# Embedding lookup of the sixteen smallest tables moved from indirect DMA to one-hot matmuls, with fields reordered and the wrap copy moved to ScalarE

A Trainium2 kernel in raw Bass, reviewed for correctness before it was run.

## The reference

~~~python
import numpy as np
import jax
import jax.numpy as jnp
def _softmax(x, axis=-1):
    return jax.nn.softmax(x, axis=axis)
def _gelu(x):
    return jax.nn.gelu(x, approximate=True)
def _silu(x):
    return jax.nn.silu(x)
def _sigmoid(x):
    return jax.nn.sigmoid(x)
def _layernorm(x, axis=-1, eps=1e-05):
    m = jnp.mean(x, axis=axis, keepdims=True)
    v = jnp.var(x, axis=axis, keepdims=True)
    return (x - m) / jnp.sqrt(v + eps)
def _scatter_add(tgt, idx, src, axis=0):
    return tgt.at[idx].add(src)
def _segment_sum(src, seg, n):
    return jax.ops.segment_sum(src, seg, n)
kernel_name = 'mk_dlrm_tower_d1_rec_r8_8823ed'
def setup_inputs(seed: int=0):
    np.random.seed(seed)
    _w = jnp.asarray
    def _rec_inputs():
        import jax
        import jax.numpy as jnp
        _tk = jax.random.key(seed)
        dense_ctx = jax.random.normal(jax.random.fold_in(_tk, 190), (2048, 16), jnp.float32)
        ids = jnp.stack([jax.random.randint(jax.random.fold_in(_tk, 200 + f), (2048,), 0, v, jnp.int32) for f, v in enumerate([12500, 1000, 1250, 1000, 1000, 12500, 1250, 125000, 125000, 12500, 12500, 1000, 1250, 125000, 1250, 125000, 1250, 125000, 1000, 1250, 1250, 1250, 1250, 1000, 1000, 1250, 12500, 125000, 12500, 125000, 125000, 125000])], axis=1)
        tbl_0 = 0.05 * jax.random.normal(jax.random.fold_in(_tk, 500 + 0), (12500, 16), jnp.float32)
        tbl_1 = 0.05 * jax.random.normal(jax.random.fold_in(_tk, 500 + 1), (1000, 16), jnp.float32)
        tbl_2 = 0.05 * jax.random.normal(jax.random.fold_in(_tk, 500 + 2), (1250, 16), jnp.float32)
        tbl_3 = 0.05 * jax.random.normal(jax.random.fold_in(_tk, 500 + 3), (1000, 16), jnp.float32)
        tbl_4 = 0.05 * jax.random.normal(jax.random.fold_in(_tk, 500 + 4), (1000, 16), jnp.float32)
        tbl_5 = 0.05 * jax.random.normal(jax.random.fold_in(_tk, 500 + 5), (12500, 16), jnp.float32)
        tbl_6 = 0.05 * jax.random.normal(jax.random.fold_in(_tk, 500 + 6), (1250, 16), jnp.float32)
        tbl_7 = 0.05 * jax.random.normal(jax.random.fold_in(_tk, 500 + 7), (125000, 16), jnp.float32)
        tbl_8 = 0.05 * jax.random.normal(jax.random.fold_in(_tk, 500 + 8), (125000, 16), jnp.float32)
        tbl_9 = 0.05 * jax.random.normal(jax.random.fold_in(_tk, 500 + 9), (12500, 16), jnp.float32)
        tbl_10 = 0.05 * jax.random.normal(jax.random.fold_in(_tk, 500 + 10), (12500, 16), jnp.float32)
        tbl_11 = 0.05 * jax.random.normal(jax.random.fold_in(_tk, 500 + 11), (1000, 16), jnp.float32)
        tbl_12 = 0.05 * jax.random.normal(jax.random.fold_in(_tk, 500 + 12), (1250, 16), jnp.float32)
        tbl_13 = 0.05 * jax.random.normal(jax.random.fold_in(_tk, 500 + 13), (125000, 16), jnp.float32)
        tbl_14 = 0.05 * jax.random.normal(jax.random.fold_in(_tk, 500 + 14), (1250, 16), jnp.float32)
        tbl_15 = 0.05 * jax.random.normal(jax.random.fold_in(_tk, 500 + 15), (125000, 16), jnp.float32)
        tbl_16 = 0.05 * jax.random.normal(jax.random.fold_in(_tk, 500 + 16), (1250, 16), jnp.float32)
        tbl_17 = 0.05 * jax.random.normal(jax.random.fold_in(_tk, 500 + 17), (125000, 16), jnp.float32)
        tbl_18 = 0.05 * jax.random.normal(jax.random.fold_in(_tk, 500 + 18), (1000, 16), jnp.float32)
        tbl_19 = 0.05 * jax.random.normal(jax.random.fold_in(_tk, 500 + 19), (1250, 16), jnp.float32)
        tbl_20 = 0.05 * jax.random.normal(jax.random.fold_in(_tk, 500 + 20), (1250, 16), jnp.float32)
        tbl_21 = 0.05 * jax.random.normal(jax.random.fold_in(_tk, 500 + 21), (1250, 16), jnp.float32)
        tbl_22 = 0.05 * jax.random.normal(jax.random.fold_in(_tk, 500 + 22), (1250, 16), jnp.float32)
        tbl_23 = 0.05 * jax.random.normal(jax.random.fold_in(_tk, 500 + 23), (1000, 16), jnp.float32)
        tbl_24 = 0.05 * jax.random.normal(jax.random.fold_in(_tk, 500 + 24), (1000, 16), jnp.float32)
        tbl_25 = 0.05 * jax.random.normal(jax.random.fold_in(_tk, 500 + 25), (1250, 16), jnp.float32)
        tbl_26 = 0.05 * jax.random.normal(jax.random.fold_in(_tk, 500 + 26), (12500, 16), jnp.float32)
        tbl_27 = 0.05 * jax.random.normal(jax.random.fold_in(_tk, 500 + 27), (125000, 16), jnp.float32)
        tbl_28 = 0.05 * jax.random.normal(jax.random.fold_in(_tk, 500 + 28), (12500, 16), jnp.float32)
        tbl_29 = 0.05 * jax.random.normal(jax.random.fold_in(_tk, 500 + 29), (125000, 16), jnp.float32)
        tbl_30 = 0.05 * jax.random.normal(jax.random.fold_in(_tk, 500 + 30), (125000, 16), jnp.float32)
        tbl_31 = 0.05 * jax.random.normal(jax.random.fold_in(_tk, 500 + 31), (125000, 16), jnp.float32)
        _rk = jax.random.fold_in(_tk, 7)
        W_top1 = 0.0441942 * jax.random.normal(jax.random.fold_in(_tk, 801), (512, 512), jnp.float32)
        W_top2 = 0.0441942 * jax.random.normal(jax.random.fold_in(_tk, 802), (512, 256), jnp.float32)
        W_top3 = 0.0625 * jax.random.normal(jax.random.fold_in(_tk, 803), (256, 1), jnp.float32)
        b_top1 = jnp.zeros((512,), jnp.float32)
        b_top2 = jnp.zeros((256,), jnp.float32)
        return (dense_ctx, ids, tbl_0, tbl_1, tbl_2, tbl_3, tbl_4, tbl_5, tbl_6, tbl_7, tbl_8, tbl_9, tbl_10, tbl_11, tbl_12, tbl_13, tbl_14, tbl_15, tbl_16, tbl_17, tbl_18, tbl_19, tbl_20, tbl_21, tbl_22, tbl_23, tbl_24, tbl_25, tbl_26, tbl_27, tbl_28, tbl_29, tbl_30, tbl_31, W_top1, b_top1, W_top2, b_top2, W_top3)
    dense_ctx, ids, tbl_0, tbl_1, tbl_2, tbl_3, tbl_4, tbl_5, tbl_6, tbl_7, tbl_8, tbl_9, tbl_10, tbl_11, tbl_12, tbl_13, tbl_14, tbl_15, tbl_16, tbl_17, tbl_18, tbl_19, tbl_20, tbl_21, tbl_22, tbl_23, tbl_24, tbl_25, tbl_26, tbl_27, tbl_28, tbl_29, tbl_30, tbl_31, W_top1, b_top1, W_top2, b_top2, W_top3 = _rec_inputs()
    def _L0_rec_setup():
        import jax, jax.numpy as jnp
        import numpy as np
        def _pair_indices(num_fields: int):
            row, col = ([], [])
            for i in range(num_fields - 1):
                for j in range(i + 1, num_fields):
                    row.append(i)
                    col.append(j)
            return (np.asarray(row, dtype=np.int32), np.asarray(col, dtype=np.int32))
        key = jax.random.key(seed)
        B, F, D = (2048, 32, 16)
        x = jax.random.normal(key, (B, F, D), dtype=jnp.float32)
        return {'x': x}
    _L0_rec_all = _L0_rec_setup()
    _L0_rec_in = {k: v for k, v in _L0_rec_all.items() if k in ()}
    del _L0_rec_all
    return {'dense_ctx': dense_ctx, 'ids': ids, 'tbl_0': tbl_0, 'tbl_1': tbl_1, 'tbl_2': tbl_2, 'tbl_3': tbl_3, 'tbl_4': tbl_4, 'tbl_5': tbl_5, 'tbl_6': tbl_6, 'tbl_7': tbl_7, 'tbl_8': tbl_8, 'tbl_9': tbl_9, 'tbl_10': tbl_10, 'tbl_11': tbl_11, 'tbl_12': tbl_12, 'tbl_13': tbl_13, 'tbl_14': tbl_14, 'tbl_15': tbl_15, 'tbl_16': tbl_16, 'tbl_17': tbl_17, 'tbl_18': tbl_18, 'tbl_19': tbl_19, 'tbl_20': tbl_20, 'tbl_21': tbl_21, 'tbl_22': tbl_22, 'tbl_23': tbl_23, 'tbl_24': tbl_24, 'tbl_25': tbl_25, 'tbl_26': tbl_26, 'tbl_27': tbl_27, 'tbl_28': tbl_28, 'tbl_29': tbl_29, 'tbl_30': tbl_30, 'tbl_31': tbl_31, 'W_top1': W_top1, 'b_top1': b_top1, 'W_top2': W_top2, 'b_top2': b_top2, 'W_top3': W_top3}
def reference(dense_ctx, ids, tbl_0, tbl_1, tbl_2, tbl_3, tbl_4, tbl_5, tbl_6, tbl_7, tbl_8, tbl_9, tbl_10, tbl_11, tbl_12, tbl_13, tbl_14, tbl_15, tbl_16, tbl_17, tbl_18, tbl_19, tbl_20, tbl_21, tbl_22, tbl_23, tbl_24, tbl_25, tbl_26, tbl_27, tbl_28, tbl_29, tbl_30, tbl_31, W_top1, b_top1, W_top2, b_top2, W_top3):
    import jax
    import jax.numpy as jnp
    def _L0_rec_ref(x):
        import jax, jax.numpy as jnp
        import numpy as np
        def _pair_indices(num_fields: int):
            row, col = ([], [])
            for i in range(num_fields - 1):
                for j in range(i + 1, num_fields):
                    row.append(i)
                    col.append(j)
            return (np.asarray(row, dtype=np.int32), np.asarray(col, dtype=np.int32))
        num_fields = x.shape[1]
        row, col = _pair_indices(num_fields)
        return jnp.sum(x[:, row, :] * x[:, col, :], axis=2)
    e = jnp.stack([tbl_0[ids[:, 0]], tbl_1[ids[:, 1]], tbl_2[ids[:, 2]], tbl_3[ids[:, 3]], tbl_4[ids[:, 4]], tbl_5[ids[:, 5]], tbl_6[ids[:, 6]], tbl_7[ids[:, 7]], tbl_8[ids[:, 8]], tbl_9[ids[:, 9]], tbl_10[ids[:, 10]], tbl_11[ids[:, 11]], tbl_12[ids[:, 12]], tbl_13[ids[:, 13]], tbl_14[ids[:, 14]], tbl_15[ids[:, 15]], tbl_16[ids[:, 16]], tbl_17[ids[:, 17]], tbl_18[ids[:, 18]], tbl_19[ids[:, 19]], tbl_20[ids[:, 20]], tbl_21[ids[:, 21]], tbl_22[ids[:, 22]], tbl_23[ids[:, 23]], tbl_24[ids[:, 24]], tbl_25[ids[:, 25]], tbl_26[ids[:, 26]], tbl_27[ids[:, 27]], tbl_28[ids[:, 28]], tbl_29[ids[:, 29]], tbl_30[ids[:, 30]], tbl_31[ids[:, 31]]], axis=1)
    z = _L0_rec_ref(e)
    z = z.reshape(z.shape[0], -1)
    h = jnp.concatenate([z, dense_ctx], axis=1)
    h = jnp.maximum(h @ W_top1 + b_top1, 0.0)
    h = jnp.maximum(h @ W_top2 + b_top2, 0.0)
    y = h @ W_top3
    return y
_drawn_inputs = setup_inputs
def setup_inputs(seed=0):
    import zlib
    import numpy as np
    out = dict(_drawn_inputs(seed))
    spreads = {'b_top1': (0.0, 0.1), 'b_top2': (0.0, 0.1)}
    factors = {'tbl_0': 5.13,
     'tbl_1': 4.794,
     'tbl_2': 4.543,
     'tbl_3': 4.594,
     'tbl_4': 3.864,
     'tbl_5': 4.949,
     'tbl_6': 4.526,
     'tbl_7': 4.033,
     'tbl_8': 4.548,
     'tbl_9': 4.489,
     'tbl_10': 4.592,
     'tbl_11': 4.315,
     'tbl_12': 4.014,
     'tbl_13': 4.257,
     'tbl_14': 4.562,
     'tbl_15': 4.513,
     'tbl_16': 4.159,
     'tbl_17': 4.793,
     'tbl_18': 4.109,
     'tbl_19': 4.501,
     'tbl_20': 4.148,
     'tbl_21': 4.351,
     'tbl_22': 4.544,
     'tbl_23': 4.689,
     'tbl_24': 4.824,
     'tbl_25': 4.17,
     'tbl_26': 4.571,
     'tbl_27': 4.422,
     'tbl_28': 4.644,
     'tbl_29': 4.452,
     'tbl_30': 4.512,
     'tbl_31': 5.047}
    for name, (base, spread) in spreads.items():
        noise = np.random.default_rng([zlib.crc32(name.encode()), seed]).standard_normal(out[name].shape)
        drawn = base * np.exp(spread * noise) if base else spread * noise
        out[name] = jnp.asarray(drawn.astype(out[name].dtype))
    for name, factor in factors.items():
        out[name] = (out[name] * factor).astype(out[name].dtype)
    return out
~~~

## The kernel before

This version passed the check below.

~~~python
from contextlib import ExitStack
import concourse.bass as bass
from concourse import mybir
P = 128
B, F, D = 2048, 32, 16
N_DENSE, H1, H2 = 16, 512, 256
N_PAIRS = F * (F - 1) // 2
TILES = B // P
SLOTS = 8
WRAP = F // 2
CHUNK = P // F
CHUNKS = (N_PAIRS + N_DENSE) // P
LAST = N_PAIRS - (CHUNKS - 1) * P
GROUP = 2
GROUPS = TILES // GROUP
GB = GROUP * P
F32 = mybir.dt.float32
I32 = mybir.dt.int32
ALU = mybir.AluOpType
ACT = mybir.ActivationFunctionType
AX = mybir.AxisListType
FIELDS = list(range(F))
def mlp_input_rows():
    rows = []
    for k in range(1, F // 2 + 1):
        for i in range(F if k < F // 2 else F // 2):
            a, b = sorted((FIELDS[i], FIELDS[(i + k) % F]))
            rows.append(a * (2 * F - a - 1) // 2 + b - a - 1)
    return rows + list(range(N_PAIRS, N_PAIRS + N_DENSE))
def dlrm_tower(nc, dense, ids, w1_rows, tables, w1, b1, w2, b2, w3, out):
    with ExitStack() as ctx:
        def sb(name, shape, dt=F32):
            return ctx.enter_context(nc.sbuf_tensor(name, shape, dt))
        def sem(name):
            return ctx.enter_context(nc.semaphore(name))
        emb = sb("emb", [P, SLOTS, (F + WRAP) * D])
        idx = sb("idx", [P, TILES, F], I32)
        prod = sb("prod", [P, CHUNKS, P * D])
        z_last = sb("z_last", [P, 2, P])
        zT = sb("zT", [P, 2, CHUNKS, GB])
        h1T = sb("h1T", [P, H1 // P, GB])
        h2T = sb("h2T", [P, H2 // P, GB])
        y = sb("y", [1, B])
        w1_sb = sb("w1_sb", [P, CHUNKS, H1])
        w2_sb = sb("w2_sb", [P, H1 // P, H2])
        w3_sb = sb("w3_sb", [P, H2 // P])
        b1_sb = sb("b1_sb", [P, H1 // P])
        b2_sb = sb("b2_sb", [P, H2 // P])
        rows_sb = sb("rows_sb", [P, CHUNKS], I32)
        ident = sb("ident", [P, P])
        bank = ctx.enter_context(nc.psum_tensor("bank", [P, 8, 512], F32))
        Z_BANK, H1_BANK, H2_BANK, Y_BANK = 0, 2, 4, 6
        ids_loaded = sem("ids_loaded")
        rows_loaded = sem("rows_loaded")
        w1_loaded = sem("w1_loaded")
        w_loaded = sem("w_loaded")
        dense_loaded = [sem(f"dense_loaded{i}") for i in range(2)]
        ident_zeroed = sem("ident_zeroed")
        ident_ready = sem("ident_ready")
        gathered = [sem(f"gathered{i}") for i in range(SLOTS)]
        wrapped = sem("wrapped")
        prod_ready = sem("prod_ready")
        turned = sem("turned")
        last_prod = sem("last_prod")
        z_last_ready = sem("z_last_ready")
        z_copied = sem("z_copied")
        h1_ready = sem("h1_ready")
        h1_done = sem("h1_done")
        h2_ready = sem("h2_ready")
        h2_done = sem("h2_done")
        y_ready = sem("y_ready")
        y_copied = sem("y_copied")
        stored = sem("stored")
        dense_v = dense.rearrange("(t p) m -> p t m", p=P)
        def tile_turned(t):
            return (CHUNKS - 1) * (t + 2)
        block = ctx.enter_context(nc.Block())
        @block.sync
        def _(sp):
            sp.dma_start(idx[:], ids.rearrange("(t p) f -> p t f", p=P)).then_inc(ids_loaded, 16)
            sp.dma_start(rows_sb[:], w1_rows).then_inc(rows_loaded, 16)
            for t in range(2):
                sp.dma_start(z_last[:, t, LAST:P], dense_v[:, t, :]).then_inc(dense_loaded[t], 16)
            sp.dma_start(w2_sb[:], w2.rearrange("(c p) n -> p c n", p=P)).then_inc(w_loaded, 16)
            sp.dma_start(w3_sb[:], w3).then_inc(w_loaded, 16)
            sp.dma_start(b1_sb[:], b1).then_inc(w_loaded, 16)
            sp.dma_start(b2_sb[:], b2).then_inc(w_loaded, 16)
            with sp.Fori(1, TILES // 2) as j:
                for s in range(2):
                    sp.wait_ge(turned, tile_turned(2 * j + s - 2))
                    sp.dma_start(z_last[:, s, LAST:P], dense_v[:, bass.ds(2 * j + s, 1), :]
                                 ).then_inc(dense_loaded[s], 16)
            sp.wait_ge(y_copied, GROUPS)
            sp.dma_start(out.rearrange("b o -> o b"), y[:]).then_inc(stored, 16)
            sp.wait_ge(stored, 16)
        @block.gpsimd
        def _(pool):
            nc.gpsimd.memset(ident[:], 0.0).then_inc(ident_zeroed, 1)
            pool.wait_ge(ident_zeroed, 1)
            nc.gpsimd.affine_select(out=ident[:], in_=ident[:], compare_op=ALU.not_equal, fill=1.0, base=0,
                                    pattern=[[-1, P]], channel_multiplier=1).then_inc(ident_ready, 1)
            pool.wait_ge(ids_loaded, 16)
            def gather(t, s):
                if t >= SLOTS:
                    pool.wait_ge(prod_ready, 3 * (t - SLOTS + 1))
                for pos, f in enumerate(FIELDS):
                    nc.gpsimd.indirect_dma_start(
                        emb[:, s, pos * D:(pos + 1) * D], None, tables[f],
                        bass.IndirectOffsetOnAxis(ap=idx[:, t, f:f + 1], axis=0)).then_inc(gathered[s], 16)
            for t in range(TILES):
                gather(t, t % SLOTS)
                if t == 0:
                    pool.wait_ge(rows_loaded, 16)
                    for c in range(CHUNKS):
                        nc.gpsimd.indirect_dma_start(
                            w1_sb[:, c, :], None, w1,
                            bass.IndirectOffsetOnAxis(ap=rows_sb[:, c:c + 1], axis=0)).then_inc(w1_loaded, 16)
        @block.vector
        def _(dve):
            nc.vector.memset(y[:, 1:2], 0.0).then_inc(turned, CHUNKS - 1)
            nc.vector.memset(y[:, 2:3], 0.0).then_inc(z_copied, 2)
            nc.vector.memset(y[:, 3:4], 0.0).then_inc(h1_done, 2)
            def products(s, c):
                k0 = 1 + c * CHUNK
                ks = CHUNK if c < CHUNKS - 1 else CHUNK - 1
                e = emb[:, s, 0:F * D].unsqueeze(1).to_broadcast([P, ks, F * D])
                e2 = windows(s, k0, ks)
                return nc.vector.tensor_tensor(
                    prod[:, c, 0:ks * F * D].rearrange("p (k x) -> p k x", k=ks), e, e2, ALU.mult)
            def windows(s, k0, ks):
                w = emb[:, s, k0 * D:k0 * D + F * D]
                w = w.unsqueeze(1).to_broadcast([P, ks, F * D])
                ap = [list(x) for x in w.ap]
                ap[1][0] = D
                return bass.AP(tensor=w.tensor, offset=w.offset, ap=ap)
            with dve.Fori(0, TILES // SLOTS) as half:
                for s in range(SLOTS):
                    t = half * SLOTS + s
                    dve.wait_ge(gathered[s], (half + 1) * 16 * F)
                    nc.vector.tensor_copy(emb[:, s, F * D:], emb[:, s, 0:WRAP * D]).then_inc(wrapped, 1)
                    dve.wait_ge(wrapped, t + 1)
                    products(s, CHUNKS - 1)
                    half_way = (CHUNK - 1) * F * D
                    nc.vector.tensor_tensor(prod[:, CHUNKS - 1, half_way:LAST * D], emb[:, s, 0:F * D // 2],
                                            emb[:, s, F * D // 2:F * D], ALU.mult).then_inc(last_prod, 1)
                    dve.wait_ge(turned, 3 * t + 1)
                    products(s, 0).then_inc(prod_ready, 1)
                    dve.wait_ge(last_prod, t + 1)
                    nc.vector.tensor_reduce(z_last[:, s % 2, 0:LAST],
                                            prod[:, CHUNKS - 1, 0:LAST * D].rearrange("p (a d) -> p a d", d=D),
                                            AX.X, ALU.add).then_inc(z_last_ready, 1)
                    dve.wait_ge(turned, 3 * t + 2)
                    products(s, 1).then_inc(prod_ready, 1)
                    dve.wait_ge(turned, 3 * t + 3)
                    products(s, 2).then_inc(prod_ready, 1)
        @block.tensor
        def _(pe):
            def sum_chunk(t, s, c):
                pe.wait_ge(prod_ready, 3 * t + c + 1)
                v = prod[:, c, :].rearrange("p (a d) -> p d a", d=D)
                for d in range(D):
                    mm = nc.tensor.matmul(bank[:, Z_BANK + s % 2, c * P:(c + 1) * P], v[:, d, :], ident[:],
                                          start=(d == 0), stop=(d == D - 1), is_transpose=True)
                mm.then_inc(turned, 1)
            def turn_last(t, s):
                pe.wait_ge(z_last_ready, t + 1)
                pe.wait_ge(dense_loaded[s % 2], (t - s % 2) * 8 + 16)
                c = CHUNKS - 1
                nc.tensor.matmul(bank[:, Z_BANK + s % 2, c * P:(c + 1) * P], z_last[:, s % 2, :], ident[:],
                                 start=True, stop=True, is_transpose=True)
            def layer1(g, half, n):
                pe.wait_ge(h1_done, 4 * g + n + 1)
                for c in range(CHUNKS):
                    mm = nc.tensor.matmul(bank[:, H1_BANK + n % 2, 0:GB], w1_sb[:, c, n * P:(n + 1) * P],
                                          zT[:, half, c, :], start=(c == 0), stop=(c == CHUNKS - 1))
                mm.then_inc(h1_ready, 1)
            def layer2(g, m):
                if m == 0:
                    pe.wait_ge(h1_done, 4 * g + 4 + 2)
                for c in range(H1 // P):
                    mm = nc.tensor.matmul(bank[:, H2_BANK + m, 0:GB], w2_sb[:, c, m * P:(m + 1) * P],
                                          h1T[:, c, :], start=(c == 0), stop=(c == H1 // P - 1))
                mm.then_inc(h2_ready, 1)
            def layer3(g):
                pe.wait_ge(h2_done, 2 * g + 2)
                for c in range(H2 // P):
                    mm = nc.tensor.matmul(bank[0:1, Y_BANK, 0:GB], w3_sb[:, c:c + 1],
                                          h2T[:, c, :], start=(c == 0), stop=(c == H2 // P - 1))
                mm.then_inc(y_ready, 1)
            def group(g, half, mlp):
                prev = 1 - half
                t = 2 * g
                pe.wait_ge(z_copied, t + 1)
                sum_chunk(t, 0, 0)
                if mlp:
                    pe.wait_ge(z_copied, t + 2)
                    layer1(g - 1, prev, 0)
                turn_last(t, 0)
                sum_chunk(t, 0, 1)
                if mlp:
                    layer1(g - 1, prev, 1)
                sum_chunk(t, 0, 2)
                if mlp:
                    layer1(g - 1, prev, 2)
                pe.wait_ge(z_copied, t + 2)
                sum_chunk(t + 1, 1, 0)
                if mlp:
                    layer1(g - 1, prev, 3)
                turn_last(t + 1, 1)
                sum_chunk(t + 1, 1, 1)
                if mlp:
                    layer2(g - 1, 0)
                    layer2(g - 1, 1)
                sum_chunk(t + 1, 1, 2)
                if mlp:
                    layer3(g - 1)
            pe.wait_ge(ident_ready, 1)
            group(0, 0, False)
            pe.wait_ge(w1_loaded, 16 * CHUNKS)
            pe.wait_ge(w_loaded, 64)
            with pe.Fori(0, GROUPS // 2 - 1) as j:
                group(2 * j + 1, 1, True)
                group(2 * j + 2, 0, True)
            group(GROUPS - 1, 1, True)
            pe.wait_ge(z_copied, TILES + 2)
            for n in range(4):
                layer1(GROUPS - 1, 1, n)
            for m in range(2):
                layer2(GROUPS - 1, m)
            layer3(GROUPS - 1)
        @block.scalar
        def _(act):
            def copy_z(t, half, s):
                act.wait_ge(turned, tile_turned(t))
                nc.scalar.copy(zT[:, half, :, s * P:(s + 1) * P],
                               bank[:, Z_BANK + s, :].rearrange("p (c b) -> p c b", c=CHUNKS)
                               ).then_inc(z_copied, 1)
            def relu1(g, n):
                act.wait_ge(h1_ready, 4 * g + n + 1)
                nc.scalar.activation(h1T[:, n, :], bank[:, H1_BANK + n % 2, 0:GB], ACT.Relu,
                                     bias=b1_sb[:, n:n + 1]).then_inc(h1_done, 1)
            def relu2(g, m):
                act.wait_ge(h2_ready, 2 * g + m + 1)
                nc.scalar.activation(h2T[:, m, :], bank[:, H2_BANK + m, 0:GB], ACT.Relu,
                                     bias=b2_sb[:, m:m + 1]).then_inc(h2_done, 1)
            def copy_y(g):
                act.wait_ge(y_ready, g + 1)
                nc.scalar.copy(y[0:1, bass.ts(g, GB)], bank[0:1, Y_BANK, 0:GB]).then_inc(y_copied, 1)
            def group(g, half):
                relu1(g - 1, 0)
                relu1(g - 1, 1)
                copy_z(2 * g, half, 0)
                relu1(g - 1, 2)
                relu1(g - 1, 3)
                relu2(g - 1, 0)
                relu2(g - 1, 1)
                copy_z(2 * g + 1, half, 1)
                copy_y(g - 1)
            act.wait_ge(w_loaded, 64)
            copy_z(0, 0, 0)
            copy_z(1, 0, 1)
            with act.Fori(0, GROUPS // 2 - 1) as j:
                group(2 * j + 1, 1)
                group(2 * j + 2, 0)
            group(GROUPS - 1, 1)
            for n in range(4):
                relu1(GROUPS - 1, n)
            for m in range(2):
                relu2(GROUPS - 1, m)
            copy_y(GROUPS - 1)
def kernel(**inputs):
    import numpy as np
    import concourse.bacc as bacc
    from concourse.bass_utils import run_bass_kernel_spmd
    nc = bacc.Bacc("TRN2", target_bir_lowering=False, num_devices=1)
    arrays = {}
    def given(name, a):
        a = np.ascontiguousarray(a)
        arrays[name] = a
        return nc.dram_tensor(name, a.shape, mybir.dt.from_np(a.dtype), kind="ExternalInput").ap()
    rows = np.array(mlp_input_rows(), np.int32).reshape(CHUNKS, P).T
    tables = [given(f"tbl_{f}", inputs[f"tbl_{f}"]) for f in range(F)]
    args = dict(dense=given("dense", inputs["dense_ctx"]), ids=given("ids", inputs["ids"]),
                w1_rows=given("w1_rows", rows), tables=tables)
    for short, name in (("w1", "W_top1"), ("w2", "W_top2")):
        args[short] = given(short, inputs[name])
    for short, name in (("b1", "b_top1"), ("b2", "b_top2"), ("w3", "W_top3")):
        args[short] = given(short, np.asarray(inputs[name]).reshape(-1, P).T)
    out = nc.dram_tensor("y_out", (B, 1), F32, kind="ExternalOutput").ap()
    dlrm_tower(nc, out=out, **args)
    r = run_bass_kernel_spmd(nc, [arrays], core_ids=[0])
    return r.results[0]["y_out"]
~~~

## The change

The sixteen smallest tables fit in SBUF, so their rows are selected on TensorE instead of being gathered row by row. Each table is laid out as ten slices of up to 125 partitions and split into three bf16 parts. One-hot masks built on VectorE pick the rows, and a second matmul adds the three parts back in fp32 with the batch on partitions. ScalarE then places the result, and its wrap copy, into `emb`, while the GpSimd queue gathers only the sixteen larger tables.

~~~diff
--- before.py
+++ after.py
@@ -14,28 +14,51 @@
 GROUP = 2
 GROUPS = TILES // GROUP
 GB = GROUP * P
 F32 = mybir.dt.float32
+BF16 = mybir.dt.bfloat16
+F16 = mybir.dt.float16
 I32 = mybir.dt.int32
 ALU = mybir.AluOpType
 ACT = mybir.ActivationFunctionType
 AX = mybir.AxisListType
-FIELDS = list(range(F))
+VOCABS = [12500, 1000, 1250, 1000, 1000, 12500, 1250, 125000, 125000, 12500, 12500, 1000, 1250, 125000, 1250, 125000,
+          1250, 125000, 1000, 1250, 1250, 1250, 1250, 1000, 1000, 1250, 12500, 125000, 12500, 125000, 125000, 125000]
+SMALL = sorted(sorted(range(F), key=lambda f: VOCABS[f])[:WRAP], key=lambda f: -VOCABS[f])
+LARGE = [f for f in range(F) if f not in SMALL]
+FIELDS = SMALL + LARGE
+SLICES = 10
+ROWS = max(VOCABS[f] for f in SMALL) // SLICES
+SHORT = sum(VOCABS[f] < ROWS * SLICES for f in SMALL)
+PAIRS = len(SMALL) // 2
+PARTS = 3
+HALF = 64
+RING = 5
 def mlp_input_rows():
     rows = []
     for k in range(1, F // 2 + 1):
         for i in range(F if k < F // 2 else F // 2):
             a, b = sorted((FIELDS[i], FIELDS[(i + k) % F]))
             rows.append(a * (2 * F - a - 1) // 2 + b - a - 1)
     return rows + list(range(N_PAIRS, N_PAIRS + N_DENSE))
-def dlrm_tower(nc, dense, ids, w1_rows, tables, w1, b1, w2, b2, w3, out):
+def dlrm_tower(nc, dense, ids, small_ids, w1_rows, tables, w1, b1, w2, b2, w3, out):
     with ExitStack() as ctx:
         def sb(name, shape, dt=F32):
             return ctx.enter_context(nc.sbuf_tensor(name, shape, dt))
         def sem(name):
             return ctx.enter_context(nc.semaphore(name))
         emb = sb("emb", [P, SLOTS, (F + WRAP) * D])
         idx = sb("idx", [P, TILES, F], I32)
+        small_emb = sb("small_emb", [P, TILES, WRAP * D])
+        tab = sb("tab", [ROWS, 2 * PAIRS, SLICES, D])
+        parts = sb("parts", [ROWS, 2, 2, SLICES, HALF], BF16)
+        row_of = sb("row_of", [ROWS, SLICES])
+        row_of_int = sb("row_of_int", [ROWS, SLICES], I32)
+        ids_int = sb("ids_int", [P, 2, B], I32)
+        ids_half = sb("ids_half", [P, 2, 2, B], F16)
+        onehot = sb("onehot", [ROWS, RING, 2, B], BF16)
+        looked_up = sb("looked_up", [P, B], BF16)
+        add_parts = sb("add_parts", [P, 2 * D], BF16)
         prod = sb("prod", [P, CHUNKS, P * D])
         z_last = sb("z_last", [P, 2, P])
         zT = sb("zT", [P, 2, CHUNKS, GB])
         h1T = sb("h1T", [P, H1 // P, GB])
@@ -49,17 +72,34 @@
         rows_sb = sb("rows_sb", [P, CHUNKS], I32)
         ident = sb("ident", [P, P])
         bank = ctx.enter_context(nc.psum_tensor("bank", [P, 8, 512], F32))
         Z_BANK, H1_BANK, H2_BANK, Y_BANK = 0, 2, 4, 6
+        LOOK_BANK, SMALL_BANK = 2, 7
         ids_loaded = sem("ids_loaded")
         rows_loaded = sem("rows_loaded")
         w1_loaded = sem("w1_loaded")
         w_loaded = sem("w_loaded")
         dense_loaded = [sem(f"dense_loaded{i}") for i in range(2)]
         ident_zeroed = sem("ident_zeroed")
         ident_ready = sem("ident_ready")
+        row_of_made = sem("row_of_made")
+        row_of_ready = sem("row_of_ready")
+        add_parts_steps = sem("add_parts_steps")
+        tab_cleared = sem("tab_cleared")
+        parts_cleared = sem("parts_cleared")
+        tab_loaded = [sem(f"tab_loaded{i}") for i in range(2)]
+        small_ids_loaded = [sem(f"small_ids_loaded{i}") for i in range(2)]
+        ids_converted = sem("ids_converted")
+        first_part = sem("first_part")
+        second_part = sem("second_part")
+        rests = sem("rests")
+        onehot_made = sem("onehot_made")
+        onehot_used = sem("onehot_used")
+        look_copied = sem("look_copied")
+        parts_added = sem("parts_added")
+        small_copied = sem("small_copied")
+        small_placed = sem("small_placed")
         gathered = [sem(f"gathered{i}") for i in range(SLOTS)]
-        wrapped = sem("wrapped")
         prod_ready = sem("prod_ready")
         turned = sem("turned")
         last_prod = sem("last_prod")
         z_last_ready = sem("z_last_ready")
@@ -77,15 +117,34 @@
         block = ctx.enter_context(nc.Block())
         @block.sync
         def _(sp):
             sp.dma_start(idx[:], ids.rearrange("(t p) f -> p t f", p=P)).then_inc(ids_loaded, 16)
+            def load_table(i, loaded):
+                rows = VOCABS[SMALL[i]] // SLICES
+                sp.dma_start(tab[0:rows, i, :, :].rearrange("p c d -> p (c d)"),
+                             tables[SMALL[i]].rearrange("(p c) d -> p (c d)", c=SLICES)).then_inc(loaded, 16)
+            def load_small_ids(i, slot):
+                sp.dma_start(ids_int[:, slot, :], small_ids[bass.ds(i, 1), :].to_broadcast([P, B])
+                             ).then_inc(small_ids_loaded[slot], 16)
+            for i in range(2):
+                load_small_ids(i, i)
+                load_table(i, tab_loaded[0])
+            for i in range(2, 2 * PAIRS - SHORT):
+                load_table(i, tab_loaded[1])
+            sp.wait_ge(tab_cleared, 1)
+            for i in range(2 * PAIRS - SHORT, 2 * PAIRS):
+                load_table(i, tab_loaded[1])
             sp.dma_start(rows_sb[:], w1_rows).then_inc(rows_loaded, 16)
             for t in range(2):
                 sp.dma_start(z_last[:, t, LAST:P], dense_v[:, t, :]).then_inc(dense_loaded[t], 16)
             sp.dma_start(w2_sb[:], w2.rearrange("(c p) n -> p c n", p=P)).then_inc(w_loaded, 16)
             sp.dma_start(w3_sb[:], w3).then_inc(w_loaded, 16)
             sp.dma_start(b1_sb[:], b1).then_inc(w_loaded, 16)
             sp.dma_start(b2_sb[:], b2).then_inc(w_loaded, 16)
+            with sp.Fori(1, PAIRS) as q:
+                for i in range(2):
+                    sp.wait_ge(ids_converted, 2 * q + i - 1)
+                    load_small_ids(2 * q + i, i)
             with sp.Fori(1, TILES // 2) as j:
                 for s in range(2):
                     sp.wait_ge(turned, tile_turned(2 * j + s - 2))
                     sp.dma_start(z_last[:, s, LAST:P], dense_v[:, bass.ds(2 * j + s, 1), :]
@@ -98,13 +157,21 @@
             nc.gpsimd.memset(ident[:], 0.0).then_inc(ident_zeroed, 1)
             pool.wait_ge(ident_zeroed, 1)
             nc.gpsimd.affine_select(out=ident[:], in_=ident[:], compare_op=ALU.not_equal, fill=1.0, base=0,
                                     pattern=[[-1, P]], channel_multiplier=1).then_inc(ident_ready, 1)
+            nc.gpsimd.iota(row_of_int[:], pattern=[[1, SLICES]], base=0, channel_multiplier=SLICES).then_inc(row_of_made, 1)
+            nc.gpsimd.memset(add_parts[:], 0.0).then_inc(add_parts_steps, 1)
+            for k in range(PARTS):
+                pool.wait_ge(add_parts_steps, k + 1)
+                v = add_parts[:].rearrange("p (t d) -> p t d", t=2)
+                nc.gpsimd.affine_select(out=v, in_=v, compare_op=ALU.not_equal, fill=1.0, base=-k * D,
+                                        pattern=[[-HALF, 2], [-1, D]], channel_multiplier=1
+                                        ).then_inc(add_parts_steps, 1)
             pool.wait_ge(ids_loaded, 16)
             def gather(t, s):
                 if t >= SLOTS:
                     pool.wait_ge(prod_ready, 3 * (t - SLOTS + 1))
-                for pos, f in enumerate(FIELDS):
+                for pos, f in enumerate(LARGE, WRAP):
                     nc.gpsimd.indirect_dma_start(
                         emb[:, s, pos * D:(pos + 1) * D], None, tables[f],
                         bass.IndirectOffsetOnAxis(ap=idx[:, t, f:f + 1], axis=0)).then_inc(gathered[s], 16)
             for t in range(TILES):
@@ -119,8 +186,42 @@
         def _(dve):
             nc.vector.memset(y[:, 1:2], 0.0).then_inc(turned, CHUNKS - 1)
             nc.vector.memset(y[:, 2:3], 0.0).then_inc(z_copied, 2)
             nc.vector.memset(y[:, 3:4], 0.0).then_inc(h1_done, 2)
+            nc.vector.memset(y[:, 4:5], 0.0).then_inc(onehot_used, RING)
+            short = 2 * PAIRS - SHORT
+            nc.vector.memset(tab[P - 32:ROWS, short:, :, :], 0.0).then_inc(tab_cleared, 1)
+            nc.vector.memset(parts[:, :, :, :, PARTS * D:], 0.0).then_inc(parts_cleared, 1)
+            dve.wait_ge(row_of_made, 1)
+            nc.vector.tensor_copy(row_of[:], row_of_int[:]).then_inc(row_of_ready, 1)
+            def rest_after_first(q, slot):
+                dve.wait_ge(first_part, q + 1)
+                t = tab[:, bass.ds(2 * q, 2), :, :]
+                nc.vector.tensor_tensor(t, t, parts[:, slot, :, :, 0:D], ALU.subtract).then_inc(rests, 1)
+            def third_part(q, slot):
+                dve.wait_ge(second_part, q + 1)
+                nc.vector.tensor_tensor(parts[:, slot, :, :, 2 * D:3 * D], tab[:, bass.ds(2 * q, 2), :, :],
+                                        parts[:, slot, :, :, D:2 * D], ALU.subtract).then_inc(rests, 1)
+            def onehots(q, slot, prefetch):
+                for c in range(SLICES):
+                    dve.wait_ge(onehot_used, SLICES * q + c + 1)
+                    for i in range(2):
+                        if c == 0:
+                            dve.wait_ge(ids_converted, 2 * q + i + 1)
+                        nc.vector.tensor_scalar(onehot[:, c % RING, i, :], ids_half[0:ROWS, slot, i, :],
+                                                row_of[:, c:c + 1], None, ALU.is_equal).then_inc(onehot_made, 1)
+                    if prefetch and c == 3:
+                        rest_after_first(q + 1, 1 - slot)
+                    if prefetch and c == 7:
+                        third_part(q + 1, 1 - slot)
+            rest_after_first(0, 0)
+            third_part(0, 0)
+            dve.wait_ge(row_of_ready, 1)
+            with dve.Fori(0, PAIRS // 2 - 1) as j:
+                onehots(2 * j, 0, True)
+                onehots(2 * j + 1, 1, True)
+            onehots(PAIRS - 2, 0, True)
+            onehots(PAIRS - 1, 1, False)
             def products(s, c):
                 k0 = 1 + c * CHUNK
                 ks = CHUNK if c < CHUNKS - 1 else CHUNK - 1
                 e = emb[:, s, 0:F * D].unsqueeze(1).to_broadcast([P, ks, F * D])
@@ -135,11 +236,10 @@
                 return bass.AP(tensor=w.tensor, offset=w.offset, ap=ap)
             with dve.Fori(0, TILES // SLOTS) as half:
                 for s in range(SLOTS):
                     t = half * SLOTS + s
-                    dve.wait_ge(gathered[s], (half + 1) * 16 * F)
-                    nc.vector.tensor_copy(emb[:, s, F * D:], emb[:, s, 0:WRAP * D]).then_inc(wrapped, 1)
-                    dve.wait_ge(wrapped, t + 1)
+                    dve.wait_ge(small_placed, t + 1)
+                    dve.wait_ge(gathered[s], (half + 1) * 16 * len(LARGE))
                     products(s, CHUNKS - 1)
                     half_way = (CHUNK - 1) * F * D
                     nc.vector.tensor_tensor(prod[:, CHUNKS - 1, half_way:LAST * D], emb[:, s, 0:F * D // 2],
                                             emb[:, s, F * D // 2:F * D], ALU.mult).then_inc(last_prod, 1)
@@ -213,8 +313,32 @@
                     layer2(g - 1, 1)
                 sum_chunk(t + 1, 1, 2)
                 if mlp:
                     layer3(g - 1)
+            def look_up(q, slot):
+                pe.wait_ge(rests, 2 * q + 2)
+                for c in range(SLICES):
+                    pe.wait_ge(onehot_made, 2 * (SLICES * q + c) + 2)
+                    for g in range(4):
+                        for i in range(2):
+                            mm = nc.tensor.matmul(bank[i * HALF:(i + 1) * HALF, LOOK_BANK + g, :],
+                                                  parts[:, slot, i, c, :],
+                                                  onehot[:, c % RING, i, g * 512:(g + 1) * 512],
+                                                  start=(c == 0), stop=(c == SLICES - 1))
+                    mm.then_inc(onehot_used, 1)
+            def whole(q):
+                for t in range(TILES):
+                    if t % (TILES // 2) == 0:
+                        pe.wait_ge(look_copied, 2 * q + 1 + t // (TILES // 2))
+                    mm = nc.tensor.matmul(bank[:, SMALL_BANK, t * 2 * D:(t + 1) * 2 * D],
+                                          looked_up[:, t * P:(t + 1) * P], add_parts[:], start=True, stop=True)
+                mm.then_inc(parts_added, 1)
+            pe.wait_ge(parts_cleared, 1)
+            pe.wait_ge(add_parts_steps, 1 + PARTS)
+            with pe.Fori(0, PAIRS // 2) as j:
+                for slot in range(2):
+                    look_up(2 * j + slot, slot)
+                    whole(2 * j + slot)
             pe.wait_ge(ident_ready, 1)
             group(0, 0, False)
             pe.wait_ge(w1_loaded, 16 * CHUNKS)
             pe.wait_ge(w_loaded, 64)
@@ -245,9 +369,16 @@
                                      bias=b2_sb[:, m:m + 1]).then_inc(h2_done, 1)
             def copy_y(g):
                 act.wait_ge(y_ready, g + 1)
                 nc.scalar.copy(y[0:1, bass.ts(g, GB)], bank[0:1, Y_BANK, 0:GB]).then_inc(y_copied, 1)
-            def group(g, half):
+            def place_small(t, slot):
+                nc.scalar.copy(emb[:, slot, :].rearrange("p (k x) -> p k x", x=WRAP * D)[:, 0:3:2, :],
+                               small_emb[:, bass.ds(t, 1), :].to_broadcast([P, 2, WRAP * D])
+                               ).then_inc(small_placed, 1)
+            def group(g, half, slot):
+                if slot is not None:
+                    place_small(2 * g + 2, slot)
+                    place_small(2 * g + 3, slot + 1)
                 relu1(g - 1, 0)
                 relu1(g - 1, 1)
                 copy_z(2 * g, half, 0)
                 relu1(g - 1, 2)
@@ -255,15 +386,47 @@
                 relu2(g - 1, 0)
                 relu2(g - 1, 1)
                 copy_z(2 * g + 1, half, 1)
                 copy_y(g - 1)
+            def convert_ids(q, slot, i):
+                act.wait_ge(small_ids_loaded[i], 16 * q + 16)
+                nc.scalar.copy(ids_half[:, slot, i, :], ids_int[:, i, :]).then_inc(ids_converted, 1)
+            def prefetch(q, slot):
+                nc.scalar.copy(parts[:, slot, :, :, 0:D], tab[:, bass.ds(2 * q, 2), :, :]).then_inc(first_part, 1)
+                convert_ids(q, slot, 0)
+                act.wait_ge(rests, 2 * q + 1)
+                nc.scalar.copy(parts[:, slot, :, :, D:2 * D], tab[:, bass.ds(2 * q, 2), :, :]
+                               ).then_inc(second_part, 1)
+                convert_ids(q, slot, 1)
+            def pair(q, slot, more):
+                if more:
+                    act.wait_ge(onehot_made, 2 * SLICES * q + 1)
+                    act.wait_ge(onehot_used, SLICES * q + RING)
+                    prefetch(q + 1, 1 - slot)
+                act.wait_ge(onehot_used, SLICES * (q + 1) + RING)
+                for h in range(2):
+                    nc.scalar.copy(looked_up[:, h * B // 2:(h + 1) * B // 2].rearrange("p (g b) -> p g b", g=2),
+                                   bank[:, LOOK_BANK + 2 * h:LOOK_BANK + 2 * h + 2, :]).then_inc(look_copied, 1)
+                act.wait_ge(parts_added, q + 1)
+                nc.scalar.copy(small_emb[:, :, bass.ds(2 * D * q, 2 * D)],
+                               bank[:, SMALL_BANK, :].rearrange("p (t x) -> p t x", t=TILES)
+                               ).then_inc(small_copied, 1)
+            act.wait_ge(tab_loaded[0], 32)
+            prefetch(0, 0)
+            act.wait_ge(tab_loaded[1], 16 * (2 * PAIRS - 2))
+            with act.Fori(0, PAIRS // 2 - 1) as j:
+                pair(2 * j, 0, True)
+                pair(2 * j + 1, 1, True)
+            pair(PAIRS - 2, 0, True)
+            pair(PAIRS - 1, 1, False)
             act.wait_ge(w_loaded, 64)
+            act.wait_ge(small_copied, PAIRS)
+            for t in range(4):
+                place_small(t, t)
             copy_z(0, 0, 0)
             copy_z(1, 0, 1)
-            with act.Fori(0, GROUPS // 2 - 1) as j:
-                group(2 * j + 1, 1)
-                group(2 * j + 2, 0)
-            group(GROUPS - 1, 1)
+            for g in range(1, GROUPS):
+                group(g, g % 2, (2 * g + 2) % SLOTS if g < GROUPS - 1 else None)
             for n in range(4):
                 relu1(GROUPS - 1, n)
             for m in range(2):
                 relu2(GROUPS - 1, m)
@@ -279,9 +442,11 @@
         arrays[name] = a
         return nc.dram_tensor(name, a.shape, mybir.dt.from_np(a.dtype), kind="ExternalInput").ap()
     rows = np.array(mlp_input_rows(), np.int32).reshape(CHUNKS, P).T
     tables = [given(f"tbl_{f}", inputs[f"tbl_{f}"]) for f in range(F)]
-    args = dict(dense=given("dense", inputs["dense_ctx"]), ids=given("ids", inputs["ids"]),
+    assert [inputs[f"tbl_{f}"].shape[0] for f in range(F)] == VOCABS
+    small_ids = np.asarray(inputs["ids"]).T[SMALL]
+    args = dict(small_ids=given("small_ids", small_ids), dense=given("dense", inputs["dense_ctx"]), ids=given("ids", inputs["ids"]),
                 w1_rows=given("w1_rows", rows), tables=tables)
     for short, name in (("w1", "W_top1"), ("w2", "W_top2")):
         args[short] = given(short, inputs[name])
     for short, name in (("b1", "b_top1"), ("b2", "b_top2"), ("w3", "W_top3")):
~~~

## The check

The check is the build for the chip, then a run in the instruction-level simulator with its race detector on. The run must end, and the outputs must be finite and agree with the reference within bounds. The ways it can end:

A. it passes
B. a data race: two accesses to the same memory (SBUF, PSUM or DRAM) that nothing orders, a PSUM bank conflict among them
C. a semaphore race: a wait that different increments can meet, or an increment or clear that is not ordered with a wait and can change what the wait sees
D. deadlock or hang: instructions wait on each other for ever, whether the build finds the cycle, the simulator stops, or the run times out
E. NaN or inf turns up in an output or on the way
F. wrong values: finite, but they differ from the reference by more than the check allows
G. a read of memory that was never written or still holds another tile's data, or an access out of bounds
H. the build refuses the kernel: no space, an operand or instruction that the hardware rules do not allow, or a check of the builder such as low-precision accumulation
I. the chip stops the program with an error

## The review, before the run

**Layout and values.** `SMALL` holds nine 1250-row fields and then seven 1000-row fields, so `ROWS` = 125, `SHORT` = 7 and `PAIRS` = 8. Table row p*10+c sits at partition p, slice c. `row_of` holds the same number through `channel_multiplier=SLICES`. Ids stay below 1250, so fp16 holds them exactly. The three bf16 parts cover a 24-bit significand, and each PSUM lookup sum has one nonzero term, so `looked_up` in bf16 is exact. `add_parts` has ones at p = 64t + 16k + d, which matches the `parts` columns. `mlp_input_rows` uses the permuted `FIELDS`, and `small_ids`, `tab` and `small_emb` all follow `SMALL` order.

**Uninitialised reads.** Short tables fill partitions 0..99. `tab[P - 32:ROWS, short:, :, :]` zeroes 96..124 first, and SP waits for `tab_cleared` before those loads. `parts` columns 48..63 are zeroed and PE waits for `parts_cleared`. Banks 2..5 and 7 are fully written before ScalarE reads them. `emb` positions 0..15 and 32..47 come from `place_small`, and 16..31 from the gathers.

**One-hot ring.** Chunk n = 10q+c waits for `onehot_used` ≥ n+1. With the initial 5, that proves chunk n-5 was consumed. PE waits for `onehot_made` ≥ 2n+2, which covers both masks.

**`parts` and `ids_half`, two slots each.** Before `prefetch(q + 1, 1 - slot)`, ScalarE waits for `onehot_made` ≥ 20q+1, so every mask of pair q-1 is done. It also waits for `onehot_used` ≥ 10q+5, so every matmul of pair q-1 is done. The `first_part`, `rests`, `second_part` chain orders the in-place update of `tab`.

**`ids_int`.** SP reloads slot i for pair q after `ids_converted` ≥ 2q+i-1, which is exactly the conversion of (q-1, i). Only one DMA per semaphore is in flight. The two `tab_loaded` semaphores are waited at their full totals, 32 and 224.

**PSUM.** The two halves of each lookup share a bank but write partitions 0..63 and 64..127. The Trainium skill's PSUM page says `first_mm` clears bits per bank and 32-partition quadrant, so the interleaved groups do not disturb each other. Banks 2..5 are reused only after `whole(q)` has waited for both `look_copied` steps. Bank 7 is rewritten only after the next pair's `look_copied`, which follows the bank-7 read in ScalarE order. The older code relied on the same kind of ordering for `Y_BANK`.

**`emb` reuse.** Group g places tiles 2g+2 and 2g+3 over the slots of tiles 2g-6 and 2g-5. By then ScalarE has passed `copy_z(2g-1)`, so VectorE has finished those tiles.

**Deadlock.** VectorE blocks after slice 3 for `first_part`, and ScalarE reaches that copy without needing any mask past slice 0. The five free ring slots let slices 0..3 proceed while PE is still in `whole(q-1)`. `place_small` has no wait of its own, and what ScalarE does before placing tiles 2g+2 and 2g+3 needs VectorE only through tile 2g-1, so the main pipeline gains no cycle.

**Space.** The SBUF tensors add up to about 205,500 bytes per partition. The Trainium skill's SBUF page gives roughly 208 KiB (212,992 bytes) usable, so it fits with about 7 KB left.

**Builder rules.** The `parts` memset has four free dimensions, and `[:, 0:3:2, :]` is a stepped slice. Both look expressible, and the first also collapses to two dimensions.

**Least trusted place.** Removing `dve.wait_ge(wrapped, t + 1)` also removed the only wait that separated `tensor_reduce` of tile t-1, which reads `prod[:, CHUNKS - 1, ...]`, from `products(s, CHUNKS - 1)` of tile t, which overwrites it. The remaining `turned` and `small_placed` waits do not prove that reduce complete. It is a write after a read on one in-order engine, with two full products between them, so the data is safe. Only a detector that demands a semaphore for same-engine write-after-read would object. The same-engine read-after-write cases all keep explicit waits (among them `last_prod`, `row_of_ready` and `small_copied`).

Chances: A 70%, B 12%, C 2%, D 3%, E 1%, F 4%, G 2%, H 5%, I 1%.

Forecast: A

## The result

The version failed with a data race.

~~~text
RaceCondition: Single-core race (core 0)
WRITE(prod) without proper synchronization with prior op READ(prod) which is DVE instruction #187, but this WRITE is only synchronized with DVE instructions through #185.
Prior Instruction I-1211 : DVE TensorReduce wait:S[last_prod]>=R[DVE_tmp_1192] out=[dt.float32@z_last_set:[[256, 128], [1, 112]]] in=[dt.float32@prod_set+6144:[[8192, 128], [16, 112], [1, 16]]] op=AluOpType.add axis=AxisListType.X  update:S[z_last_ready]++1
Current Instruction I-1224 : DVE TensorTensor wait:S[gathered1]>=R[DVE_tmp_1199] out=[dt.float32@prod_set+6144:[[8192, 128], [1, 1536]]] in=[dt.float32@emb_set+768:[[6144, 128], [0, 3], [1, 512]], dt.float32@emb_set+976:[[6144, 128], [16, 3], [1, 512]]] op=AluOpType.mult 
~~~

## The repair

A later version passed the same check. Against the failing version:

~~~diff
--- before.py
+++ after.py
@@ -253,6 +253,7 @@
                     products(s, 1).then_inc(prod_ready, 1)
                     dve.wait_ge(turned, 3 * t + 3)
                     products(s, 2).then_inc(prod_ready, 1)
+                    dve.wait_ge(z_last_ready, t + 1)
         @block.tensor
         def _(pe):
             def sum_chunk(t, s, c):
@@ -390,28 +391,35 @@
             def convert_ids(q, slot, i):
                 act.wait_ge(small_ids_loaded[i], 16 * q + 16)
                 nc.scalar.copy(ids_half[:, slot, i, :], ids_int[:, i, :]).then_inc(ids_converted, 1)
-            def prefetch(q, slot):
+            def first(q, slot):
                 nc.scalar.copy(parts[:, slot, :, :, 0:D], tab[:, bass.ds(2 * q, 2), :, :]).then_inc(first_part, 1)
-                convert_ids(q, slot, 0)
-                act.wait_ge(rests, 2 * q + 1)
+            def second(q, slot):
                 nc.scalar.copy(parts[:, slot, :, :, D:2 * D], tab[:, bass.ds(2 * q, 2), :, :]
                                ).then_inc(second_part, 1)
-                convert_ids(q, slot, 1)
             def pair(q, slot, more):
                 if more:
                     act.wait_ge(onehot_made, 2 * SLICES * q + 1)
                     act.wait_ge(onehot_used, SLICES * q + RING)
-                    prefetch(q + 1, 1 - slot)
+                    convert_ids(q + 1, 1 - slot, 0)
+                    first(q + 1, 1 - slot)
+                    act.wait_ge(rests, 2 * q + 3)
+                    convert_ids(q + 1, 1 - slot, 1)
+                    second(q + 1, 1 - slot)
                 act.wait_ge(onehot_used, SLICES * (q + 1) + RING)
                 for h in range(2):
                     nc.scalar.copy(looked_up[:, h * B // 2:(h + 1) * B // 2].rearrange("p (g b) -> p g b", g=2),
                                    bank[:, LOOK_BANK + 2 * h:LOOK_BANK + 2 * h + 2, :]).then_inc(look_copied, 1)
                 act.wait_ge(parts_added, q + 1)
+                act.nop()
                 nc.scalar.copy(small_emb[:, :, bass.ds(2 * D * q, 2 * D)],
                                bank[:, SMALL_BANK, :].rearrange("p (t x) -> p t x", t=TILES)
                                ).then_inc(small_copied, 1)
             act.wait_ge(tab_loaded[0], 32)
-            prefetch(0, 0)
+            first(0, 0)
+            convert_ids(0, 0, 0)
+            act.wait_ge(rests, 1)
+            second(0, 0)
+            convert_ids(0, 0, 1)
             act.wait_ge(tab_loaded[1], 16 * (2 * PAIRS - 2))
             with act.Fori(0, PAIRS // 2 - 1) as j:
                 pair(2 * j, 0, True)
~~~

## Which parts matter

Each of these was run through the same check:

- only the part of the repair at lines 256 to 256 (from `@block.tensor`) of the failing version: passed the check
- only the part of the repair at lines 410 to 410 (from `nc.scalar.copy(small_emb[:, :, bass.ds(2 * D * q, 2 * D)],`) of the failing version: failed with a data race, as before

## Why

**The fault.** `prod[:, CHUNKS - 1, ...]` is a single buffer used again for every tile, with VectorE both writing and reading it. In each tile, `products(s, CHUNKS - 1)` and the tail `tensor_tensor` write it, then `nc.vector.tensor_reduce(z_last[:, s % 2, 0:LAST], ...)` reads it. The next tile's `products(s, CHUNKS - 1)` overwrites it.

In the earlier kernel, each tile began with a VectorE copy ending in `.then_inc(wrapped, 1)`, followed by `dve.wait_ge(wrapped, t + 1)`. That copy stood after the previous tile's reduce in the same in-order stream, so waiting for it also covered the reduce. The wait looked as if it served only the read of `emb`, but it guarded `prod` as well. The change moved the copy to ScalarE and removed the wait.

The new first waits do not replace it:

- `dve.wait_ge(small_placed, t + 1)` counts ScalarE copies. For tiles 0 to 3 they are made before the group loop and depend on no reduce.
- `dve.wait_ge(gathered[s], ...)` counts DMAs.
- The `turned` waits look one tile back. The semaphore starts at 3, so `turned >= 3 * t + 3` shows that PE finished the chunks of tile t-1 (and, because PE waits on `z_last_ready` in `turn_last`, that tile t-1's reduce is done), but nothing about the reduce of tile t.
- The last wait in tile t on one of its own VectorE instructions is `dve.wait_ge(last_prod, t + 1)`, before the reduce. It covers the tail `tensor_tensor` and nothing after it.

**The numbers.** Counting VectorE instructions from 1:

- 6 memsets and the `row_of` copy make 7.
- The first rest and third part make 9.
- 8 pairs of 20 masks make 169.
- 7 prefetches of 2 make 183.

Tile 0 then has `products(s, CHUNKS - 1)` as 184, the tail as 185, `products(s, 0)` as 186 and the reduce as 187. This is the message: the read is #187, and the write is "only synchronized with DVE instructions through #185". The write waits on `gathered1`, so it is the first product of tile 1, in the first trip. Both accesses start at `prod_set+6144`.

**The repair.** The added `dve.wait_ge(z_last_ready, t + 1)` at the end of each tile removes the fault. Only the reduce increments `z_last_ready`, once per tile, so the value t + 1 means that the reduce of tile t has completed. The reduce is earlier in the same stream, so the wait cannot block for ever. It is a true ordering between reader and writer, and that part alone passed the check.

The `act.nop()` part alone failed with the same race and has no bearing on it. Splitting `prefetch` into `first` and `second`, and moving the `convert_ids` calls, was not run alone. Since line 256 alone passes, the check does not need it.

**Not settled.** The evidence does not show why the ScalarE code was reordered or why the `nop` was added. Restoring a wait elsewhere, such as before the next tile's first product, would rest on the same argument but was not run.

## On a chip

Harm on a chip is not shown and looks unlikely: the overwrite is on the same in-order engine as the read, with `products(s, 1)` and `products(s, 2)` between them in the code. The Trainium skill's "VectorE: DVE Perf Modes" page measures stale data for a same-engine read after write with no semaphore, and says that one intervening VectorE op removes it. It gives no measurement for a write after a read, so harm is neither proved nor excluded.

## The review in hindsight

The review found the exact pair of accesses and the removed wait, and named them as its least trusted place, but chose A with B at 12%. It rightly said that the remaining `turned` and `small_placed` waits "do not prove that reduce complete".

The step that went wrong is "It is a write after a read on one in-order engine, with two full products between them, so the data is safe." This answers whether the data survives, while the check asks whether a semaphore orders the accesses. The next sentence, "Only a detector that demands a semaphore for same-engine write-after-read would object", states the open question, and the forecast then takes the lenient answer without any line to support it.

The code gave reason to weigh it the other way. The passing version had a completed-instruction wait between this reduce and the next overwrite. The other chunks of `prod` are overwritten only behind a `turned` wait that proves their reader done. After the change, this chunk was the only part of `prod` reused with no such wait. An unordered pair found by tracing should have moved the forecast to B.

## What to carry to other kernels

When a change removes an instruction together with its wait, list everything the wait covered, not just the operand it seems to serve: here the wait on VectorE's later copy also covered the reduce before it in that stream. This does not carry over to DMAs in general, which need not complete in the order an engine issues them. For each buffer that one engine reads and then overwrites in the next trip, find the semaphore value that proves the read complete. The race detector in the run above rejected a same-engine write after a read that lacked one, even with other instructions in between.
